# A change to a kernel

A Trainium2 kernel in Tile for eight cores. Each change is traced through the code before it is run; then its result is given, and at the end why.

## The inputs

From the reference program:

~~~python
kernel_name = 'mk_adj_resnorm_d4_adj_r2_878009'
~~~

The reference program's inputs, by name, type and shape, before any split over the cores:

~~~text
x: bfloat16 [64, 128, 256]
adj: bfloat16 [64, 128, 128]
nodemask: bfloat16 [64, 128]
L0_gnn_W1: bfloat16 [512, 256]
L0_gnn_b1: bfloat16 [512]
L0_gnn_gamma: bfloat16 [512]
L0_gnn_beta: bfloat16 [512]
L0_gnn_W2: bfloat16 [256, 512]
L0_gnn_b2: bfloat16 [256]
L1_gnn_W: bfloat16 [256, 256]
L1_gnn_a: bfloat16 [512, 1]
L2_gnn_W: bfloat16 [256, 256]
L2_gnn_b: bfloat16 [256]
L3_gnn_Wqk: bfloat16 [256, 512]
L3_gnn_Wv: bfloat16 [256, 256]
~~~

## The kernel

This version passes the check below.

~~~python
from contextlib import ExitStack
import concourse.bass as bass
from concourse import mybir
_R = ("core_a", "core_b", "hbm")
EPS = 1e-5
NEG = -9e15
def input_shard_spec():
    return {
        "x": (_R, None, None),
        "adj": (_R, None, None),
        "nodemask": (_R, None),
    }
def cV(n, rate=1, ps=0, ptr=0, acc=0):
    return ((62 if ps else 66) + 60 * ptr + n / rate) / 0.96 + 65 * acc
def cS(n, ps=0, ptr=0, acc=0):
    return ((61 if ps else 112) + n) / 1.2 + 93 * (ptr + acc)
def cP(n):
    return 140 + 1.9 * n
def cT(cols, k):
    return cols * 0.6 + 8 * k
class PS:
    def __init__(self, shape, dt):
        self.shape, self.dt, self.t = shape, dt, None
    def __getitem__(self, i):
        return self.t[i]
class Op:
    __slots__ = ("alts", "r", "w", "deps", "succ", "bl", "npred", "t0", "t1", "eng", "fn", "ready", "bias", "idx", "need", "cand", "cost")
class Plan:
    def __init__(self):
        self.ops, self.wr, self.rd, self.bias = [], {}, {}, 0.0
        self.users = {}
    def op(self, r, w, **alts):
        o = Op()
        o.alts = list(alts.items())
        o.r, o.w = [self._k(k) for k in r], [self._k(k) for k in w]
        o.deps, o.succ, o.bias, o.idx = set(), [], self.bias, len(self.ops)
        for t, s in o.r:
            for q, s2 in self.wr.get(id(t), ()):
                if s is None or s2 is None or s == s2:
                    o.deps.add(q)
            self.rd.setdefault(id(t), []).append((o, s))
        for t, s in o.w:
            for q, s2 in self.wr.get(id(t), []) + self.rd.get(id(t), []):
                if q is not o and (s is None or s2 is None or s == s2):
                    o.deps.add(q)
            self.wr.setdefault(id(t), []).append((o, s))
        for t in {id(t): t for t, _ in o.r + o.w}.values():
            if isinstance(t, PS):
                self.users.setdefault(id(t), []).append(o)
        self.ops.append(o)
        return o
    @staticmethod
    def _k(k):
        return k if isinstance(k, tuple) else (k, None)
    LAT = {"T": 260, "V": 140, "S": 140, "P": 140, "D": 2500}
    PRICE = {"V": 0.8, "S": 0.4, "P": 0.1}
    def link(self):
        for o in self.ops:
            for d in o.deps:
                d.succ.append(o)
            o.need = [t for t in {id(t): t for t, _ in o.r + o.w}.values() if isinstance(t, PS)]
            m = min(a[1][0] for a in o.alts)
            o.cand = [(e, c, fn, 0.0 if len(o.alts) == 1 else 0.5 * (c - m) + self.PRICE[e] * c) for e, (c, fn) in o.alts]
        for o in reversed(self.ops):
            c = min(a[1][0] for a in o.alts)
            o.bl = c + max((s.bl + self.LAT.get(o.alts[0][0], 0) for s in o.succ), default=0.0)
    def run(self, stagger, slot, alloc=None, nbanks=8):
        LAT = self.LAT
        free = {}
        bank_free, busy = [0.0] * nbanks, [False] * nbanks
        bank_of, left = {}, {k: len(v) for k, v in self.users.items()}
        for o in self.ops:
            o.npred, o.ready = len(o.deps), 0.0
        avail = [o for o in self.ops if not o.npred]
        end = 0.0
        while avail:
            best = None
            fb = sorted(bank_free[i] for i in range(nbanks) if not busy[i])
            for o in avail:
                base = o.ready
                n = sum(id(t) not in bank_of for t in o.need)
                if n:
                    if len(fb) < n:
                        continue
                    base = max(base, fb[n - 1])
                pr = stagger * o.bias - o.bl
                for e, c, fn, pen in o.cand:
                    s = max(base, free.get(e, 0.0))
                    key = ((s + pen) // slot, pr, o.idx)
                    if best is None or key < best[0]:
                        best = (key, o, e, c, fn, s)
            assert best is not None, "no PSUM bank"
            _, o, e, c, fn, s = best
            for t in o.need:
                if id(t) not in bank_of:
                    i = min((i for i in range(nbanks) if not busy[i]), key=lambda i: bank_free[i])
                    busy[i] = True
                    bank_of[id(t)] = i
                    if alloc:
                        t.t = alloc(t.shape, t.dt, i)
            t1 = s + c
            free[e] = t1
            o.eng, o.cost = e, c
            end = max(end, t1)
            if alloc:
                fn()
            avail.remove(o)
            lat = LAT.get(e, 0)
            for q in o.succ:
                q.npred -= 1
                q.ready = max(q.ready, t1 + lat)
                if not q.npred:
                    avail.append(q)
            for t in o.need:
                left[id(t)] -= 1
                if not left[id(t)]:
                    i = bank_of[id(t)]
                    busy[i] = False
                    bank_free[i] = t1 + lat
        return end
def kernel(tc, ins, outs):
    nc = tc.nc
    f32, bf = mybir.dt.float32, mybir.dt.bfloat16
    A = mybir.AluOpType
    F = mybir.ActivationFunctionType
    X = mybir.AxisListType.X
    V, S, P, T = nc.vector, nc.scalar, nc.gpsimd, nc.tensor
    out = outs[0]
    NG, G = 8, 2
    NB = NG // G
    N = G * 128
    pl = Plan()
    op = pl.op
    with ExitStack() as st:
        sb = st.enter_context(tc.tile_pool(name="sb", bufs=1))
        pp = st.enter_context(tc.tile_pool(name="pp", bufs=1, space=bass.MemoryType.PSUM))
        def tl(shape, dt, name):
            return sb.tile(shape, dt, name=name, tag=name)
        def ps(shape, dt=f32):
            return PS(shape, dt)
        def alloc(shape, dt, i):
            return pp.tile(shape, dt, name=f"ps{i}", tag=f"ps{i}")
        adj0 = tl([128, G, 128], bf, "adj0")
        adjr = tl([128, NG - G, 128], bf, "adjr")
        x0 = tl([128, G, 256], bf, "x0")
        xr = tl([128, NG - G, 256], bf, "xr")
        w1n = tl([128, 4, 256], bf, "w1n")
        w2n = tl([128, 2, 512], bf, "w2n")
        small = tl([24, 128], bf, "small")
        b2B = tl([128, 256], bf, "b2B")
        bgB = tl([128, 256], bf, "bgB")
        wg1 = tl([128, 2, 256], bf, "wg1")
        wg2 = tl([128, 2, 256], bf, "wg2")
        wqk = tl([128, 2, 512], bf, "wqk")
        wv = tl([128, 2, 256], bf, "wv")
        def load(eng, t0, dst, src, key=None):
            q = {nc.sync: "D", nc.scalar: "S", P: "P"}[eng]
            eng.dma_start(out=dst, in_=src)
            return t0
        def ready(key, t):
            o = op([], [key], D0=(t, lambda: None))
            return o
        def arrives(t, *tiles):
            for x_ in tiles:
                o = op([], [x_], **{f"L{len(pl.ops)}": (t, lambda: None)})
        idf = tl([128, 128], f32, "idf")
        P.memset(idf[:], 0.0)
        P.affine_select(out=idf[:], in_=idf[:], compare_op=A.not_equal, fill=1.0, base=0,
                        pattern=[[-1, 128]], channel_multiplier=1)
        warm = tl([128, 1], f32, "warm")
        V.memset(warm[:], 0.0)
        S.activation(out=warm[:], in_=warm[:], func=F.Exp)
        nc.sync.dma_start(out=adj0[:], in_=ins["adj"][0:G].rearrange("g n m -> n g m"))
        nc.scalar.dma_start(out=small[0:4, :], in_=ins["L0_gnn_b1"].rearrange("(c p) -> c p", p=128))
        nc.scalar.dma_start(out=small[4:12, :], in_=ins["nodemask"][:, :])
        nc.sync.dma_start(out=x0[:], in_=ins["x"][0:G].rearrange("g n d -> n g d"))
        P.dma_start(out=small[12:16, :], in_=ins["L0_gnn_gamma"].rearrange("(c p) -> c p", p=128))
        P.dma_start(out=small[16:20, :], in_=ins["L0_gnn_beta"].rearrange("(c p) -> c p", p=128))
        nc.scalar.dma_start(out=small[20:24, :], in_=ins["L1_gnn_a"].rearrange("(c p) o -> c (p o)", p=128))
        nc.sync.dma_start(out=w1n[:], in_=ins["L0_gnn_W1"].rearrange("(c p) d -> p c d", p=128))
        P.dma_start(out=b2B[:], in_=ins["L0_gnn_b2"][:].partition_broadcast(128))
        nc.sync.dma_start(out=adjr[:], in_=ins["adj"][G:NG].rearrange("g n m -> n g m"))
        nc.scalar.dma_start(out=w2n[:], in_=ins["L0_gnn_W2"].rearrange("(c p) d -> p c d", p=128))
        nc.sync.dma_start(out=xr[:], in_=ins["x"][G:NG].rearrange("g n d -> n g d"))
        nc.sync.dma_start(out=wg1[:], in_=ins["L1_gnn_W"].rearrange("(c p) d -> p c d", p=128))
        nc.sync.dma_start(out=wg2[:], in_=ins["L2_gnn_W"].rearrange("(c p) d -> p c d", p=128))
        P.dma_start(out=bgB[:], in_=ins["L2_gnn_b"][:].partition_broadcast(128))
        nc.sync.dma_start(out=wqk[:], in_=ins["L3_gnn_Wqk"].rearrange("(c p) d -> p c d", p=128))
        nc.sync.dma_start(out=wv[:], in_=ins["L3_gnn_Wv"].rearrange("(c p) d -> p c d", p=128))
        arrives(1800, adj0)
        arrives(3000, small, x0)
        arrives(4000, w1n, b2B)
        arrives(5000, w2n)
        arrives(5500, adjr)
        arrives(6500, xr)
        arrives(7000, wg1)
        arrives(8000, wg2, bgB)
        arrives(9000, wqk, wv)
        idb = tl([128, 128], bf, "idb")
        id2 = tl([128, 128], bf, "id2")
        ones = tl([128, 128], bf, "ones")
        nhalf = tl([128, 8], f32, "nhalf")
        cn = tl([128, 1], bf, "cn")
        V.memset(cn[:], -1.0 / 256)
        cm = tl([128, 2, 256], bf, "cm")
        V.tensor_copy(out=idb[:], in_=idf[:])
        V.memset(ones[:], 1.0)
        P.memset(nhalf[:], -0.5)
        V.tensor_scalar(out=id2[:], in0=idf[:], scalar1=2.0, scalar2=None, op0=A.mult)
        P.memset(cm[:], -1.0 / 256)
        for k in range(2):
            V.tensor_scalar(out=cm[:, k, k * 128:(k + 1) * 128], in0=idf[:], scalar1=1.0 / 256, scalar2=None, op0=A.subtract)
        arrives(1000, idf, idb, id2, ones, nhalf, cn)
        arrives(2500, cm)
        smT = tl([128, 24], f32, "smT")
        p = ps([128, 24], bf)
        op([small, idb], [p], T=(60, lambda p=p: T.transpose(p[:], small[:], idb[:24, :24])))
        op([p], [smT], V=(cV(24, 1, 1), lambda p=p: V.tensor_copy(out=smT[:], in_=p[:])))
        B1, MK, GA, BE, AA = 0, 4, 12, 16, 20
        def col(i, n):
            return smT[:, i:i + n]
        def bc(ap, n):
            return ap.unsqueeze(2).to_broadcast([128, ap.shape[1], n])
        def adj_g(b, g):
            return adj0[:, g, :] if b == 0 else adjr[:, (b - 1) * G + g, :]
        def adj_b(b):
            return adj0[:] if b == 0 else adjr[:, (b - 1) * G:b * G, :]
        def x_g(b, g):
            return x0[:, g, :] if b == 0 else xr[:, (b - 1) * G + g, :]
        def x_b(b):
            return x0[:] if b == 0 else xr[:, (b - 1) * G:b * G, :]
        def evac(dst, dkey, src, skey, n, rate=1, r=()):
            op([skey, *r], [dkey], S=(cS(n, 1), lambda: S.copy(out=dst(), in_=src())),
               V=(cV(n, rate, 1), lambda: V.tensor_copy(out=dst(), in_=src())))
        def scaled(dst, src, dkey, pairs, n, r=()):
            dt_, st_, sc_ = dst, src, pairs
            def onP():
                P.tensor_tensor(out=dt_(), in0=st_(), in1=bc(sc_(), n), op=A.mult)
            def onV():
                for g in range(G):
                    V.tensor_scalar(out=dt_()[:, g, :], in0=st_()[:, g, :], scalar1=sc_()[:, g:g + 1], scalar2=None, op0=A.mult)
            op(list(r), [dkey], P=(cP(G * n), onP), V=(G * cV(n, 4, 0, 1), onV))
        idg = idb[:].unsqueeze(1).to_broadcast([128, G, 128])
        AD = [dict() for _ in range(NB)]
        D = [dict() for _ in range(NB)]
        W = {}
        def adj_prep(b):
            src = adj0 if b == 0 else adjr
            pT = ps([128, G, 128], bf)
            def f():
                for g in range(G):
                    T.transpose(pT[:, g, :], adj_g(b, g), idb[:])
            op([src, idb], [pT], T=(cT(N, G), f))
            adjT = tl([128, G, 128], bf, f"adjT{b}")
            HT = tl([128, G, 128], bf, f"HT{b}")
            H = tl([128, G, 128], bf, f"H{b}")
            op([pT], [HT], V=(cV(N, 2, 1), lambda: V.tensor_scalar(out=HT[:], in0=pT[:], scalar1=0.0, scalar2=None, op0=A.not_equal)))
            evac(lambda: adjT[:], adjT, lambda: pT[:], pT, N, 2)
            op([src], [H], V=(cV(N, 4), lambda: V.tensor_scalar(out=H[:], in0=adj_b(b), scalar1=0.0, scalar2=None, op0=A.not_equal)))
            pc = ps([128, 2, G])
            def f():
                for g in range(G):
                    T.matmul(pc[:, 0, g:g + 1], H[:, g, :], ones[:, 0:1], start=True, stop=True)
                    T.matmul(pc[:, 1, g:g + 1], HT[:, g, :], adjT[:, g, 0:1], start=True, stop=True)
            op([H, HT, adjT, ones], [pc], T=(2 * G * 40, f))
            mx = tl([128, 2, G], f32, f"mx{b}")
            rc = tl([128, 2, G], f32, f"rc{b}")
            Dn = tl([128, G], f32, f"Dn{b}")
            op([pc], [mx], V=(cV(4, 1, 1), lambda: V.tensor_scalar(out=mx[:], in0=pc[:], scalar1=1.2e-38, scalar2=None, op0=A.max)))
            op([mx], [rc], V=(cV(16), lambda: V.reciprocal(out=rc[:], in_=mx[:])))
            op([pc, rc], [Dn], V=(cV(4, 1, 1), lambda: V.scalar_tensor_tensor(
                out=Dn[:], in0=pc[:, 1, :], scalar=0.0, in1=rc[:, 1, :], op0=A.is_gt, op1=A.mult)))
            HBT = tl([128, G, 128], bf, f"HBT{b}")
            HD = tl([128, G, 128], bf, f"HD{b}")
            scaled(lambda: HBT[:], lambda: HT[:], HBT, lambda: rc[:, 0, :], 128, [HT, rc])
            scaled(lambda: HD[:], lambda: H[:], HD, lambda: Dn[:], 128, [H, Dn])
            pH = ps([128, G, 128], bf)
            def f():
                for g in range(G):
                    T.transpose(pH[:, g, :], HD[:, g, :], idb[:])
            op([HD, idb], [pH], T=(cT(N, G), f))
            HDT = tl([128, G, 128], bf, f"HDT{b}")
            evac(lambda: HDT[:], HDT, lambda: pH[:], pH, N, 2)
            pP = ps([128, G, 128])
            def f():
                for g in range(G):
                    T.matmul(pP[:, g, :], HBT[:, g, :], HDT[:, g, :], start=True, stop=True)
            op([HBT, HDT], [pP], T=(cT(N, G), f))
            PT = tl([128, G, 128], bf, f"PT{b}")
            evac(lambda: PT[:], PT, lambda: pP[:], pP, N)
            AD[b].update(adjT=adjT, HT=HT, PT=PT)
        def adj_prep2(b):
            d = AD[b]
            adjT, HT = d["adjT"], d["HT"]
            nm = tl([128, G, 128], bf, f"nm{b}")
            AT = tl([128, G, 128], bf, f"AT{b}")
            op([adjT], [nm], V=(cV(N, 4), lambda: V.tensor_scalar(out=nm[:], in0=adjT[:], scalar1=0.5, scalar2=NEG, op0=A.is_le, op1=A.mult)))
            op([HT, idb], [AT], V=(cV(N, 2), lambda: V.tensor_tensor(out=AT[:], in0=HT[:], in1=idg, op=A.max)))
            pd = ps([128, G])
            def f():
                for g in range(G):
                    T.matmul(pd[:, g:g + 1], AT[:, g, :], ones[:, 0:1], start=True, stop=True)
            op([AT, ones], [pd], T=(80, f))
            deg = tl([128, G], f32, f"deg{b}")
            dinv = tl([128, G], f32, f"dinv{b}")
            sqd = tl([128, G], f32, f"sqd{b}")
            evac(lambda: deg[:], deg, lambda: pd[:], pd, G)
            op([deg, nhalf], [dinv], P=(700, lambda: P.tensor_tensor(out=dinv[:], in0=deg[:], in1=nhalf[:, 0:G], op=A.pow)))
            op([deg, dinv], [sqd], V=(cV(G), lambda: V.tensor_tensor(out=sqd[:], in0=deg[:], in1=dinv[:], op=A.mult)))
            ATd = tl([128, G, 128], bf, f"ATd{b}")
            dS = tl([128, G, 128], bf, f"dS{b}")
            aM = tl([128, G, 128], bf, f"aM{b}")
            scaled(lambda: ATd[:], lambda: AT[:], ATd, lambda: dinv[:], 128, [AT, dinv])
            def onP():
                P.tensor_tensor(out=dS[:], in0=idg, in1=bc(sqd[:], 128), op=A.mult)
            def onV():
                for g in range(G):
                    V.tensor_scalar(out=dS[:, g, :], in0=idb[:], scalar1=sqd[:, g:g + 1], scalar2=None, op0=A.mult)
            op([idb, sqd], [dS], P=(cP(N), onP), V=(G * cV(128, 4, 0, 1), onV))
            scaled(lambda: aM[:], lambda: adjT[:], aM, lambda: col(MK + b * G, G), 128, [adjT, smT])
            d.update(nm=nm, dinv=dinv, ATd=ATd, dS=dS, aM=aM)
        def prep_L0a():
            w1T = tl([128, 2, 512], bf, "w1T")
            for k in range(2):
                p = ps([128, 512], bf)
                def f(p=p, k=k):
                    for c in range(4):
                        T.transpose(p[:, c * 128:(c + 1) * 128], w1n[:, c, k * 128:(k + 1) * 128], idb[:])
                op([w1n, idb], [p], T=(cT(512, 4), f))
                evac(lambda k=k: w1T[:, k, :], (w1T, k), lambda p=p: p[:], p, 512, 2)
            W["w1T"] = w1T
        def prep_L0b():
            w2T = tl([128, 4, 256], bf, "w2T")
            for h in range(2):
                p = ps([128, 2, 256], bf)
                def f(p=p, h=h):
                    for i in range(2):
                        for k in range(2):
                            T.transpose(p[:, i, k * 128:(k + 1) * 128], w2n[:, k, (2 * h + i) * 128:(2 * h + i + 1) * 128], idb[:])
                op([w2n, idb], [p], T=(cT(512, 4), f))
                evac(lambda h=h: w2T[:, 2 * h:2 * h + 2, :], (w2T, h), lambda p=p: p[:], p, 512, 2)
            gr = tl([128, 8, 128], bf, "gr")
            onesg = ones[:].unsqueeze(1).to_broadcast([128, 4, 128])
            def f():
                P.tensor_tensor(out=gr[:, 0:4, :], in0=onesg, in1=bc(col(GA, 4), 128), op=A.mult)
                P.tensor_tensor(out=gr[:, 4:8, :], in0=onesg, in1=bc(col(BE, 4), 128), op=A.mult)
            def f2():
                for c in range(8):
                    V.tensor_scalar(out=gr[:, c, :], in0=ones[:], scalar1=col(GA + c, 1), scalar2=None, op0=A.mult)
            op([smT, ones], [gr], P=(2 * cP(512), f), V=(8 * cV(128, 4, 0, 1), f2))
            pm = ps([128, 2, 256])
            def f():
                for j in range(2):
                    for c in range(4):
                        T.matmul(pm[:, j, :], gr[:, 4 * j + c, :], w2T[:, c, :], start=(c == 0), stop=(c == 3))
            op([gr, w2T], [pm], T=(cT(2048, 8), f))
            w2x = tl([128, 4, 264], bf, "w2x")
            bwB = tl([128, 256], bf, "bwB")
            wm = tl([128, 256], f32, "wm")
            op([pm], [wm], S=(cS(256, 1), lambda: S.mul(out=wm[:], in_=pm[:, 0, :], mul=1.0 / 512)))
            op([pm], [bwB], S=(cS(256, 1), lambda: S.copy(out=bwB[:], in_=pm[:, 1, :])))
            op([], [(w2x, "m")], P=(200, lambda: P.memset(w2x[:, :, 256:264], 1.0 / 512)))
            for c in range(4):
                op([w2T, smT, wm], [(w2x, c)], V=(cV(256, 1, 0, 1), lambda c=c: V.scalar_tensor_tensor(
                    out=w2x[:, c, 0:256], in0=w2T[:, c, :], scalar=col(GA + c, 1), in1=wm[:], op0=A.mult, op1=A.subtract)))
            b2h = tl([128, 256], bf, "b2h")
            op([b2B], [b2h], V=(cV(256, 4), lambda: V.tensor_scalar(out=b2h[:], in0=b2B[:], scalar1=0.5, scalar2=None, op0=A.mult)))
            W.update(w2x=w2x, bwB=bwB, b2h=b2h)
        def prep_L1():
            p = ps([128, 2, 256], bf)
            def f(p=p):
                for o_ in range(2):
                    for k in range(2):
                        T.transpose(p[:, o_, k * 128:(k + 1) * 128], wg1[:, k, o_ * 128:(o_ + 1) * 128], idb[:])
            op([wg1, idb], [p], T=(cT(512, 4), f))
            wgT = tl([128, 2, 256], bf, "wgT")
            evac(lambda: wgT[:], wgT, lambda p=p: p[:], p, 512, 2)
            ar = tl([128, 4, 128], bf, "ar")
            onesg = ones[:].unsqueeze(1).to_broadcast([128, 4, 128])
            op([smT, ones], [ar], P=(cP(512), lambda: P.tensor_tensor(out=ar[:], in0=onesg, in1=bc(col(AA, 4), 128), op=A.mult)))
            p2 = ps([128, 2, 2, 128])
            def f():
                for k in range(2):
                    for j in range(2):
                        for o_ in range(2):
                            T.matmul(p2[:, k, j, :], wgT[:, o_, k * 128:(k + 1) * 128], ar[:, 2 * j + o_, :], start=(o_ == 0), stop=(o_ == 1))
            op([wgT, ar], [p2], T=(cT(1024, 8), f))
            war = tl([128, 2, 2, 128], bf, "war")
            evac(lambda: war[:], war, lambda: p2[:], p2, 512)
            W["war"] = war
        def prep_L3():
            wqT = tl([128, 4, 256], bf, "wqT")
            for h in range(2):
                p = ps([128, 2, 256])
                def f(p=p, h=h):
                    for i in range(2):
                        c = 2 * h + i
                        for k in range(2):
                            T.matmul(p[:, i, :], wqk[:, k, c * 128:(c + 1) * 128], cm[:, k, :], start=(k == 0), stop=(k == 1))
                op([wqk, cm], [p], T=(cT(1024, 4), f))
                evac(lambda h=h: wqT[:, 2 * h:2 * h + 2, :], (wqT, h), lambda p=p: p[:], p, 512)
            pm = ps([128, 2, 256])
            def f():
                for k in range(2):
                    for c in range(2):
                        T.matmul(pm[:, k, :], wqT[:, c, k * 128:(k + 1) * 128], wqT[:, 2 + c, :], start=(c == 0), stop=(c == 1))
            op([wqT], [pm], T=(cT(1024, 4), f))
            M = tl([128, 2, 256], bf, "M")
            op([pm], [M], S=(cS(512, 1), lambda: S.mul(out=M[:], in_=pm[:], mul=1.0 / 16)),
               V=(cV(512, 1, 1), lambda: V.tensor_scalar(out=M[:], in0=pm[:], scalar1=1.0 / 16, scalar2=None, op0=A.mult)))
            pt = ps([128, 2, 256])
            def f():
                for o_ in range(2):
                    for k in range(2):
                        T.matmul(pt[:, o_, :], wv[:, k, o_ * 128:(o_ + 1) * 128], cm[:, k, :], start=(k == 0), stop=(k == 1))
            op([cm, wv], [pt], T=(cT(1024, 4), f))
            wvT = tl([128, 2, 256], bf, "wvT")
            evac(lambda: wvT[:], wvT, lambda: pt[:], pt, 512)
            pv = ps([128, 2, 256])
            def f():
                for k in range(2):
                    for o_ in range(2):
                        T.matmul(pv[:, k, :], wvT[:, o_, k * 128:(k + 1) * 128], cm[:, o_, :], start=(o_ == 0), stop=(o_ == 1))
            op([cm, wvT], [pv], T=(cT(1024, 4), f))
            wvc = tl([128, 2, 256], bf, "wvc")
            evac(lambda: wvc[:], wvc, lambda: pv[:], pv, 512)
            W.update(M=M, wvc=wvc)
        def ln_stats(b, tag, src, skey, psum):
            stt = tl([128, G, 6], f32, f"st_{tag}{b}")
            mv = tl([128, G, 2], f32, f"mv_{tag}{b}")
            for g in range(G):
                op([skey(g)], [(stt, g)], V=(cV(256, 1, psum), lambda g=g: V.bn_stats(out=stt[:, g, :], in_=src(g))))
            for g in range(G):
                op([(stt, g)], [(mv, g)], V=(75, lambda g=g: V.bn_aggr(out=mv[:, g, :], in_=stt[:, g, :])))
            return mv
        def rstd_of(b, tag, var, key):
            r = tl([128, G], f32, f"r_{tag}{b}")
            ve = tl([128, G], f32, f"ve_{tag}{b}")
            def f():
                P.tensor_scalar(out=ve[:], in0=var(), scalar1=EPS, scalar2=None, op0=A.add)
                P.tensor_tensor(out=r[:], in0=ve[:], in1=nhalf[:, 0:G], op=A.pow)
            op([key, nhalf], [r], P=(900, f))
            return r
        def transposed(b, tag, x):
            p = ps([128, 2, G, 128], bf)
            for g in range(G):
                def f(g=g):
                    for k in range(2):
                        T.transpose(p[:, k, g, :], x[:, g, k * 128:(k + 1) * 128], idb[:])
                op([(x, g), idb], [(p, g)], T=(cT(256, 2), f))
            xT = tl([128, 2, N], bf, f"xT_{tag}{b}")
            evac(lambda: xT[:], xT, lambda: p[:].rearrange("p k g n -> p k (g n)"), p, 2 * N, 2)
            return xT
        def L0(b):
            d, ad = D[b], AD[b]
            PT = ad["PT"]
            xk = x0 if b == 0 else xr
            b2h, w1T, w2x, bwB = W["b2h"], W["w1T"], W["w2x"], W["bwB"]
            xb = tl([128, G, 256], bf, f"xb{b}")
            b2g = b2h[:].unsqueeze(1).to_broadcast([128, G, 256])
            op([xk, b2h], [xb], P=(cP(512), lambda: P.tensor_tensor(out=xb[:], in0=x_b(b), in1=b2g, op=A.add)),
               V=(cV(512, 2), lambda: V.tensor_tensor(out=xb[:], in0=x_b(b), in1=b2g, op=A.add)))
            p1 = ps([128, 2, G, 128])
            def f():
                for k in range(2):
                    for g in range(G):
                        T.matmul(p1[:, k, g, :], x_g(b, g)[:, k * 128:(k + 1) * 128], PT[:, g, :], start=True, stop=True)
            op([xk, PT], [p1], T=(cT(512, 4), f))
            t1 = tl([128, 2, N], bf, f"t1{b}")
            evac(lambda: t1[:], t1, lambda: p1[:].rearrange("p k g n -> p k (g n)"), p1, 512)
            rT = tl([128, 4, N], bf, f"rT{b}")
            for h in range(2):
                p = ps([128, 2, N])
                for i in range(2):
                    c = 2 * h + i
                    def f(p=p, c=c, i=i):
                        for k in range(2):
                            T.matmul(p[:, i, :], w1T[:, k, c * 128:(c + 1) * 128], t1[:, k, :], start=(k == 0), stop=(k == 1))
                    op([w1T, t1], [(p, i)], T=(cT(2 * N, 2), f))
                for i in range(2):
                    c = 2 * h + i
                    op([(p, i), smT], [(rT, c)],
                       S=(cS(N, 1, 1), lambda p=p, c=c, i=i: S.activation(out=rT[:, c, :], in_=p[:, i, :], func=F.Relu, bias=col(B1 + c, 1))),
                       V=(cV(N, 1, 1, 1), lambda p=p, c=c, i=i: V.tensor_scalar(
                           out=rT[:, c, :], in0=p[:, i, :], scalar1=col(B1 + c, 1), scalar2=0.0, op0=A.add, op1=A.max)))
            hv = tl([128, G], f32, f"hv{b}")
            e2 = tl([128, G], f32, f"e2{b}")
            junk = tl([128, G, 128], bf, f"gj{b}")
            qs = []
            for g in range(G):
                p = ps([128, 512])
                def f(p=p, g=g):
                    for c in range(4):
                        T.matmul(p[:, 264:392], rT[:, c, g * 128:(g + 1) * 128], rT[:, c, g * 128:(g + 1) * 128],
                                 start=(c == 0), stop=(c == 3))
                    for c in range(4):
                        T.matmul(p[:, 0:257], rT[:, c, g * 128:(g + 1) * 128], w2x[:, c, 0:257], start=(c == 0), stop=(c == 3))
                op([rT, w2x], [p], T=(cT(4 * 385, 8), f))
                op([p, idf], [(e2, g), (junk, g)], V=(cV(128, 1, 1, 0, 1), lambda p=p, g=g: V.scalar_tensor_tensor(
                    out=junk[:, g, :], in0=p[:, 264:392], scalar=1.0 / 512, in1=idf[:], op0=A.mult, op1=A.mult,
                    accum_out=e2[:, g:g + 1])))
                op([p, (e2, g)], [(hv, g)], V=(130, lambda p=p, g=g: V.scalar_tensor_tensor(
                    out=hv[:, g:g + 1], in0=p[:, 256:257], scalar=p[:, 256:257], in1=e2[:, g:g + 1],
                    op0=A.mult, op1=A.subtract, reverse1=True)))
                qs.append(p)
            rh = rstd_of(b, "h", lambda: hv[:], hv)
            v = tl([128, G, 256], bf, f"v0{b}")
            for g in range(G):
                op([qs[g], rh], [(v, g)],
                   S=(cS(256, 1, 1), lambda g=g: S.activation(out=v[:, g, :], in_=qs[g][:, 0:256], func=F.Copy, scale=rh[:, g:g + 1])),
                   V=(cV(256, 1, 1, 1), lambda g=g: V.tensor_scalar(
                       out=v[:, g, :], in0=qs[g][:, 0:256], scalar1=rh[:, g:g + 1], scalar2=None, op0=A.mult)))
            y = ps([128, G, 256])
            for g in range(G):
                def f(g=g):
                    T.matmul(y[:, g, :], PT[:, g, :], bwB[:], start=True, stop=False)
                    T.matmul(y[:, g, :], id2[:], xb[:, g, :], start=False, stop=False)
                    T.matmul(y[:, g, :], PT[:, g, :], v[:, g, :], start=False, stop=True)
                op([PT, bwB, xb, id2, (v, g)], [(y, g)], T=(cT(768, 3), f))
            mv = ln_stats(b, "l0", lambda g: y[:, g, :], lambda g: (y, g), 1)
            r = rstd_of(b, "l0", lambda: mv[:, :, 1], mv)
            nmr = tl([128, G], f32, f"nmr{b}")
            op([mv, r], [nmr], V=(cV(G), lambda: V.scalar_tensor_tensor(out=nmr[:], in0=mv[:, :, 0], scalar=-1.0, in1=r[:], op0=A.mult, op1=A.mult)))
            x1 = tl([128, G, 256], bf, f"x1{b}")
            for g in range(G):
                op([(y, g), mv, r, nmr], [(x1, g)],
                   S=(cS(256, 1, 2), lambda g=g: S.activation(
                       out=x1[:, g, :], in_=y[:, g, :], func=F.Identity, scale=r[:, g:g + 1], bias=nmr[:, g:g + 1])),
                   V=(cV(256, 1, 1, 2), lambda g=g: V.tensor_scalar(
                       out=x1[:, g, :], in0=y[:, g, :], scalar1=mv[:, g, 0:1], scalar2=r[:, g:g + 1], op0=A.subtract, op1=A.mult)))
            d["x1"] = x1
        def L1(b):
            d, ad = D[b], AD[b]
            x1, war, nm = d["x1"], W["war"], ad["nm"]
            xT = transposed(b, "1", x1)
            p = ps([128, G, 128])
            def f():
                pf = p[:].rearrange("p a b -> p (a b)")
                for k in range(2):
                    T.matmul(pf, war[:, k, 0, :], xT[:, k, :], start=(k == 0), stop=False)
                T.matmul(pf, idb[:], nm[:].rearrange("p a b -> p (a b)"), start=False, stop=False)
                for g in range(G):
                    for k in range(2):
                        T.matmul(p[:, g, :], xT[:, k, g * 128:(g + 1) * 128], war[:, k, 1, :], start=False,
                                 stop=(g == G - 1 and k == 1))
            op([war, xT, nm, idb], [p], T=(cT(3 * N + 4 * 128, 7), f))
            sc = tl([128, G, 128], f32, f"sc{b}")
            op([p], [sc], S=(cS(N, 1), lambda: S.copy(out=sc[:], in_=p[:])))
            mxn = tl([128, G], f32, f"mxn{b}")
            op([p], [mxn], V=(cV(N, 1, 1), lambda: V.tensor_reduce(out=mxn[:], in_=p[:], axis=X, op=A.max, negate=True)))
            nmx = tl([128, G], f32, f"nmx{b}")
            op([mxn], [nmx], V=(cV(G), lambda: V.scalar_tensor_tensor(
                out=nmx[:], in0=mxn[:], scalar=0.2, in1=mxn[:], op0=A.mult, op1=A.min)))
            e = tl([128, G, 128], f32, f"e{b}")
            op([sc], [e], V=(cV(N), lambda: V.scalar_tensor_tensor(out=e[:], in0=sc[:], scalar=0.2, in1=sc[:], op0=A.mult, op1=A.max)))
            at = tl([128, G, 128], bf, f"at{b}")
            sm = tl([128, G], f32, f"sm{b}")
            for g in range(G):
                op([e, nmx], [(at, g), (sm, g)], S=(cS(128, 0, 1, 1), lambda g=g: S.activation(
                    out=at[:, g, :], in_=e[:, g, :], func=F.Exp, bias=nmx[:, g:g + 1], accum_out=sm[:, g:g + 1])))
            rs = tl([128, G], f32, f"rs{b}")
            op([sm], [rs], V=(cV(16), lambda: V.reciprocal(out=rs[:], in_=sm[:])))
            wh = tl([128, G, 256], bf, f"wh{b}")
            pw = ps([128, G, 256])
            def f():
                for g in range(G):
                    for k in range(2):
                        T.matmul(pw[:, g, :], xT[:, k, g * 128:(g + 1) * 128], wg1[:, k, :], start=(k == 0), stop=(k == 1))
            op([xT, wg1], [pw], T=(cT(4 * 256, 4), f))
            for g in range(G):
                op([pw, rs], [(wh, g)],
                   S=(cS(256, 1, 1), lambda g=g: S.activation(out=wh[:, g, :], in_=pw[:, g, :], func=F.Copy, scale=rs[:, g:g + 1])),
                   V=(cV(256, 1, 1, 1), lambda g=g: V.tensor_scalar(
                       out=wh[:, g, :], in0=pw[:, g, :], scalar1=rs[:, g:g + 1], scalar2=None, op0=A.mult)))
            ph = ps([128, G, 256])
            for g in range(G):
                op([(at, g), (wh, g)], [(ph, g)], T=(cT(256, 1), lambda g=g: T.matmul(ph[:, g, :], at[:, g, :], wh[:, g, :], start=True, stop=True)))
            ex = tl([128, G, 256], bf, f"ex{b}")
            mn = tl([128, G, 256], bf, f"mn{b}")
            em = tl([128, G, 256], bf, f"em{b}")
            t = tl([128, G, 256], bf, f"t1r{b}")
            op([ph], [ex], S=(cS(512, 1), lambda: S.activation(out=ex[:], in_=ph[:], func=F.Exp)))
            op([ex], [mn], V=(cV(512, 4), lambda: V.tensor_scalar(out=mn[:], in0=ex[:], scalar1=1.0, scalar2=-1.0, op0=A.min, op1=A.add)))
            op([mn, x1], [em], V=(cV(512, 2), lambda: V.tensor_tensor(out=em[:], in0=mn[:], in1=x1[:], op=A.add)),
               P=(cP(512), lambda: P.tensor_tensor(out=em[:], in0=mn[:], in1=x1[:], op=A.add)))
            op([ph, em], [t], V=(cV(512, 1, 1), lambda: V.scalar_tensor_tensor(
                out=t[:], in0=ph[:], scalar=0.0, in1=em[:], op0=A.max, op1=A.add)))
            mv = ln_stats(b, "l1", lambda g: t[:, g, :], lambda g: t, 0)
            r = rstd_of(b, "l1", lambda: mv[:, :, 1], mv)
            x2 = tl([128, G, 256], bf, f"x2{b}")
            for g in range(G):
                op([t, mv, r], [(x2, g)], V=(cV(256, 4, 0, 2), lambda g=g: V.tensor_scalar(
                    out=x2[:, g, :], in0=t[:, g, :], scalar1=mv[:, g, 0:1], scalar2=r[:, g:g + 1], op0=A.subtract, op1=A.mult)))
            d["x2"] = x2
        def L2(b):
            d, ad = D[b], AD[b]
            x2, ATd, dS, dinv = d["x2"], ad["ATd"], ad["dS"], ad["dinv"]
            p2 = ps([128, 2, G, 128])
            for g in range(G):
                def f(g=g):
                    for k in range(2):
                        T.matmul(p2[:, k, g, :], x2[:, g, k * 128:(k + 1) * 128], ATd[:, g, :], start=True, stop=True)
                op([(x2, g), ATd], [(p2, g)], T=(cT(256, 2), f))
            t2 = tl([128, 2, N], bf, f"t2{b}")
            evac(lambda: t2[:], t2, lambda: p2[:].rearrange("p k g n -> p k (g n)"), p2, 512)
            pa = ps([128, G, 256])
            th = tl([128, G, 256], bf, f"th{b}")
            t3 = tl([128, G, 256], bf, f"t3{b}")
            for g in range(G):
                def f(g=g):
                    T.matmul(pa[:, g, :], dS[:, g, :], bgB[:], start=True, stop=False)
                    for k in range(2):
                        T.matmul(pa[:, g, :], t2[:, k, g * 128:(g + 1) * 128], wg2[:, k, :], start=False, stop=(k == 1))
                op([dS, bgB, t2, wg2], [(pa, g)], T=(cT(768, 3), f))
            for g in range(G):
                op([(pa, g), dinv], [(th, g)], S=(cS(256, 1, 1), lambda g=g: S.activation(
                    out=th[:, g, :], in_=pa[:, g, :], func=F.Tanh, scale=dinv[:, g:g + 1])))
            op([th, x2], [t3], V=(cV(512, 2), lambda: V.tensor_tensor(out=t3[:], in0=th[:], in1=x2[:], op=A.add)),
               P=(cP(512), lambda: P.tensor_tensor(out=t3[:], in0=th[:], in1=x2[:], op=A.add)))
            d.update(t3=t3)
        oT = [tl([128, G, 256], bf, f"o{b}") for b in range(NB)]
        OUT = object()
        every = [tl([128, 8, G, 256], bf, f"every{b}") for b in range(NB)]
        ov = out[:, :, :].rearrange("(r b g) n f -> b n r g f", r=8, b=NB)
        def L3(b):
            d, ad = D[b], AD[b]
            t3, aM = d["t3"], ad["aM"]
            M, wvc = W["M"], W["wvc"]
            rb = tl([128, G], bf, f"rb{b}")
            rm = tl([128, G], f32, f"rm{b}")
            ve = tl([128, G], f32, f"ve{b}")
            xT = transposed(b, "3", t3)
            pm = ps([128, G])
            def f():
                for g in range(G):
                    for k in range(2):
                        T.matmul(pm[:, g:g + 1], xT[:, k, g * 128:(g + 1) * 128], cn[:, 0:1], start=(k == 0), stop=(k == 1))
            op([xT, cn], [pm], T=(4 * 40, f))
            nm3 = tl([128, G], f32, f"nm3{b}")
            evac(lambda: nm3[:], nm3, lambda: pm[:], pm, G)
            vs3 = tl([128, G], f32, f"vs3{b}")
            r3 = tl([128, G], f32, f"r3{b}")
            v3 = tl([128, G], f32, f"v3{b}")
            sq = tl([128, G, 256], bf, f"sq{b}")
            for g in range(G):
                op([t3, nm3], [(sq, g), (vs3, g)], S=(cS(256, 0, 1, 1), lambda g=g: S.activation(
                    out=sq[:, g, :], in_=t3[:, g, :], func=F.Square, bias=nm3[:, g:g + 1], accum_out=vs3[:, g:g + 1])))
            def f():
                P.tensor_scalar(out=v3[:], in0=vs3[:], scalar1=1.0 / 256, scalar2=EPS, op0=A.mult, op1=A.add)
                P.tensor_tensor(out=r3[:], in0=v3[:], in1=nhalf[:, 0:G], op=A.pow)
            op([vs3, nhalf], [r3, v3], P=(900, f))
            op([r3], [rb], V=(cV(G), lambda: V.tensor_copy(out=rb[:], in_=r3[:])), P=(150, lambda: P.tensor_copy(out=rb[:], in_=r3[:])))
            op([r3, smT], [rm], P=(160, lambda: P.tensor_tensor(out=rm[:], in0=r3[:], in1=col(MK + b * G, G), op=A.mult)))
            op([v3], [ve], P=(160, lambda: P.tensor_scalar(out=ve[:], in0=v3[:], scalar1=EPS, scalar2=None, op0=A.mult)))
            pq = ps([128, 2, N])
            def f():
                for k in range(2):
                    for j in range(2):
                        T.matmul(pq[:, k, :], M[:, j, k * 128:(k + 1) * 128], xT[:, j, :], start=(j == 0), stop=(j == 1))
            op([M, xT], [pq], T=(cT(4 * N, 4), f))
            qT = tl([128, 2, N], bf, f"qT{b}")
            evac(lambda: qT[:], qT, lambda: pq[:], pq, 512)
            pg = ps([128, G, 128])
            def f():
                for g in range(G):
                    for k in range(2):
                        T.matmul(pg[:, g, :], xT[:, k, g * 128:(g + 1) * 128], qT[:, k, g * 128:(g + 1) * 128],
                                 start=(k == 0), stop=(k == 1))
            op([xT, qT], [pg], T=(cT(512, 4), f))
            pr = tl([128, G, 128], bf, f"pr{b}")
            op([pg, aM], [pr], V=(cV(N, 1, 1), lambda: V.tensor_tensor(out=pr[:], in0=pg[:], in1=aM[:], op=A.mult)))
            pw = ps([128, G])
            def f():
                for g in range(G):
                    T.matmul(pw[:, g:g + 1], pr[:, g, :], rb[:, g:g + 1], start=True, stop=True)
            op([pr, rb], [pw], T=(80, f))
            w = tl([128, G], f32, f"w{b}")
            op([pw, rm], [w], V=(cV(G, 1, 1), lambda: V.tensor_tensor(out=w[:], in0=pw[:], in1=rm[:], op=A.mult)))
            pt = ps([G, 128])
            op([w, idf], [pt], T=(350, lambda: T.transpose(pt[:], w[:], idf[:])))
            mxn = tl([G, 1], f32, f"wmx{b}")
            op([pt], [mxn], V=(cV(128, 1, 1), lambda: V.tensor_reduce(out=mxn[:], in_=pt[:], axis=X, op=A.max, negate=True)))
            we = tl([G, 128], f32, f"we{b}")
            ws = tl([G, 1], f32, f"ws{b}")
            op([pt, mxn], [we, ws], S=(cS(128, 1, 1, 1), lambda: S.activation(out=we[:], in_=pt[:], func=F.Exp, bias=mxn[:], accum_out=ws[:])))
            wr = tl([G, 1], f32, f"wr{b}")
            op([ws], [wr], V=(cV(16), lambda: V.reciprocal(out=wr[:], in_=ws[:])))
            wn = tl([G, 128], f32, f"wn{b}")
            op([we, wr], [wn], V=(cV(128, 2, 0, 1), lambda: V.tensor_scalar(out=wn[:], in0=we[:], scalar1=wr[:], scalar2=None, op0=A.mult)))
            pa = ps([128, G])
            op([wn, idf], [pa], T=(250, lambda: T.transpose(pa[:], wn[:], idf[:G, :G])))
            al = tl([128, G], f32, f"al{b}")
            evac(lambda: al[:], al, lambda: pa[:], pa, G)
            u = tl([128, G, 256], bf, f"u{b}")
            pv = ps([128, G, 256])
            def f():
                for g in range(G):
                    for k in range(2):
                        T.matmul(pv[:, g, :], xT[:, k, g * 128:(g + 1) * 128], wvc[:, k, :], start=(k == 0), stop=(k == 1))
            op([xT, wvc, wn], [pv], T=(cT(1024, 4), f))
            for g in range(G):
                op([pv, al, t3], [(u, g)], V=(cV(256, 1, 1, 1), lambda g=g: V.scalar_tensor_tensor(
                    out=u[:, g, :], in0=pv[:, g, :], scalar=al[:, g:g + 1], in1=t3[:, g, :], op0=A.mult, op1=A.add)))
            vsu = tl([128, G], f32, f"vsu{b}")
            for g in range(G):
                op([(u, g), nm3], [(sq, g), (vsu, g)], S=(cS(256, 0, 1, 1), lambda g=g: S.activation(
                    out=sq[:, g, :], in_=u[:, g, :], func=F.Square, bias=nm3[:, g:g + 1], accum_out=vsu[:, g:g + 1])))
            vf = tl([128, G], f32, f"vf{b}")
            r = tl([128, G], f32, f"rf{b}")
            op([ve, vsu], [vf], V=(cV(G), lambda: V.scalar_tensor_tensor(
                out=vf[:], in0=vsu[:], scalar=1.0 / 256, in1=ve[:], op0=A.mult, op1=A.add)))
            op([vf, nhalf], [r], P=(700, lambda: P.tensor_tensor(out=r[:], in0=vf[:], in1=nhalf[:, 0:G], op=A.pow)))
            o = oT[b]
            for g in range(G):
                op([(u, g), nm3, r], [(o, g)], V=(cV(256, 4, 0, 2), lambda g=g: V.tensor_scalar(
                    out=o[:, g, :], in0=u[:, g, :], scalar1=nm3[:, g:g + 1], scalar2=r[:, g:g + 1], op0=A.add, op1=A.mult)))
            def send():
                inc = cc.remote_dma_broadcast_einops(every[b][:], o[:], remote_sem=cc.sems[b], repeat="R p g f -> S p R g f")
                cc.wait_inc(cc.sems[b], inc, acquire=[every[b][:]])
            op([o], [every[b]], P=(3000, send))
            for g in range(G):
                op([every[b]], [(ov, b, g)[0:2] if False else (OUT, (b, g))], D=(1600, lambda: None))
        with tc.collective(replica_groups=[list(range(8))], shared_outs=[e[:] for e in every], sems=NB) as cc:
            adj_prep(0)
            prep_L0a()
            prep_L0b()
            L0(0)
            adj_prep2(0)
            prep_L1()
            L1(0)
            L2(0)
            prep_L3()
            L3(0)
            for b in range(1, NB):
                pl.bias = float(b)
                adj_prep(b)
                L0(b)
                adj_prep2(b)
                L1(b)
                L2(b)
                L3(b)
            pl.link()
            best = min((pl.run(sg, sl), sg, sl) for sg in (0.0, 3000.0, 6000.0, 9000.0, 12000.0) for sl in (1.0, 100.0, 250.0))
            with tc.manual_schedule():
                pl.run(best[1], best[2], alloc)
            print(best, {e: round(sum(o.cost for o in pl.ops if o.eng == e)) for e in "TVSPD"})
        for b in range(NB):
            for g in range(G):
                (nc.sync, nc.scalar)[g % 2].dma_start(out=ov[b][:, :, g, :], in_=every[b][:, :, g, :])
~~~

## The check

Each version is built for the chip and then run in the instruction-level simulator with its race detector on. The run must end, and the outputs must be finite and agree with the reference within bounds. A version can fail by a data race, a semaphore race, a deadlock, NaN or inf, wrong values, a read of memory that it has not written, or a refusal by the build. The simulator fills memory that was never written with NaN and refuses most reads of bytes that still belong to an earlier tile. Tile gives a tile its slot at its first write; tiles of one tag take their slots in the order in which the code first writes them, while other ready work may be reordered; a deadlock over slots is found when the kernel is built. The race detector takes semaphore waits and drains, with what follows from them, as order. Queue order serves between TensorE's matmuls and transposes, except in the row-tile case below; on another engine it does not order a compute instruction's write after an earlier compute instruction's read, whatever the distance. It also counts as data races, when nothing orders them, two engines on one PSUM bank and 32-partition quadrant, reads included; two matmuls from different row tiles of one tiling mode into one bank and quadrant; and two Pool instructions in which different Q7 cores both read or both write the same 16 partitions, the cores being counted from each operand's start partition. A wait on an engine's compute instruction covers its earlier compute instructions. Most reads of SBUF or PSUM bytes last written under another tensor's name are refused, padding included.

## Change 1, to the kernel above

~~~diff
--- before.py
+++ after.py
@@ -1,6 +1,7 @@
 from contextlib import ExitStack
 import concourse.bass as bass
 from concourse import mybir
+from concourse.libnrt import PhysicalAddress, get_dma_mask_from_physical, logical_to_physical_core_id
 _R = ("core_a", "core_b", "hbm")
 EPS = 1e-5
 NEG = -9e15
@@ -620,7 +621,7 @@
             d.update(t3=t3)
         oT = [tl([128, G, 256], bf, f"o{b}") for b in range(NB)]
         OUT = object()
-        every = [tl([128, 8, G, 256], bf, f"every{b}") for b in range(NB)]
+        every = [tl([128, 7, G, 256], bf, f"every{b}") for b in range(NB)]
         ov = out[:, :, :].rearrange("(r b g) n f -> b n r g f", r=8, b=NB)
         def L3(b):
             d, ad = D[b], AD[b]
@@ -715,11 +716,34 @@
                 op([(u, g), nm3, r], [(o, g)], V=(cV(256, 4, 0, 2), lambda g=g: V.tensor_scalar(
                     out=o[:, g, :], in0=u[:, g, :], scalar1=nm3[:, g:g + 1], scalar2=r[:, g:g + 1], op0=A.add, op1=A.mult)))
             def send():
-                inc = cc.remote_dma_broadcast_einops(every[b][:], o[:], remote_sem=cc.sems[b], repeat="R p g f -> S p R g f")
-                cc.wait_inc(cc.sems[b], inc, acquire=[every[b][:]])
-            op([o], [every[b]], P=(3000, send))
-            for g in range(G):
-                op([every[b]], [(ov, b, g)[0:2] if False else (OUT, (b, g))], D=(1600, lambda: None))
+                total = 0
+                for arm in tc.SwitchCoreId([mybir.EngineType.Pool]):
+                    rank = arm.logical % 8
+                    root = arm.logical - rank
+                    if rank:
+                        dst, mask = route(arm, rank)
+                        cc.remote_dma(every[b][:, rank - 1], o[:], remote_sem=cc.sems[b], pid=dst.pnc, routing_id=dst.rid,
+                                      dma_engine_mask=mask)
+                    else:
+                        cc.wait_entry_barrier(synchronizes=[every[b][:]])
+                        total = sum(bin(route(arm, r)[1]).count("1") for r in range(1, 8))
+                        cc.wait_inc(cc.sems[b], total, acquire=[every[b][:]])
+            def store(g):
+                nc.sync.dma_start(out=ov[b][:, 1:8, g, :], in_=every[b][:, :, g, :])
+            def store_own():
+                nc.sync.dma_start(out=ov[b][:, 0, :, :], in_=o[:])
+            arr = object()
+            op([o], [(OUT, (b, "own"))], D=(200, store_own))
+            op([o], [arr], P=(300, send))
+            op([arr], [every[b]], **{f"L{b}": (1500, lambda: None)})
+            for g in range(G):
+                op([every[b]], [(OUT, (b, g))], D=(1400, lambda g=g: store(g)))
+        def route(arm, r):
+            root = arm.logical - arm.logical % 8
+            node = arm.node_id_4
+            src = logical_to_physical_core_id(root + r, node)
+            dst = logical_to_physical_core_id(root, node)
+            return PhysicalAddress.from_phys(dst), get_dma_mask_from_physical(src, dst)
         with tc.collective(replica_groups=[list(range(8))], shared_outs=[e[:] for e in every], sems=NB) as cc:
             adj_prep(0)
             prep_L0a()
@@ -744,6 +768,3 @@
             with tc.manual_schedule():
                 pl.run(best[1], best[2], alloc)
             print(best, {e: round(sum(o.cost for o in pl.ops if o.eng == e)) for e in "TVSPD"})
-        for b in range(NB):
-            for g in range(G):
-                (nc.sync, nc.scalar)[g % 2].dma_start(out=ov[b][:, :, g, :], in_=every[b][:, :, g, :])
~~~

### Trace

1. Hunks in order.
 - The import adds `PhysicalAddress`, `get_dma_mask_from_physical` and `logical_to_physical_core_id`.
 - `every[b]` shrinks from [128, 8, G, 256] to [128, 7, G, 256], for four tiles b = 0..3 with tags `every0`..`every3`.
 - `send()` loses the broadcast and its wait. It gains a Pool switch over core ids, a `cc.remote_dma` per non-zero rank, and an entry barrier plus `wait_inc` for rank 0. It touches `cc.sems[b]`.
 - `store`, `store_own`, the key `arr`, a pseudo-op on `L{b}` and `route` are new.
 - The final loop of stores on sync and scalar is removed. All stores now go on sync, inside the schedule.

2. Shapes and space. `every[b]` goes from 8·2·256·2 = 8192 bytes per partition to 7168, so SBUF use falls. `ov` has axes b n r g f, so `ov[b][:, 1:8, g, :]` is [128, 7, 256]. `every[b][:, :, g, :]` is also [128, 7, 256]. `ov[b][:, 0, :, :]` is [128, 2, 256], as is `o[:]`. The remote destination `every[b][:, rank - 1]` is [128, 2, 256] for rank 1..7, giving indices 0..6. All are in bounds. Rank r lands at index r-1 and is stored at output row r, which is the right row on rank 0.

3. Planner. Is `arr = object()` a legal key? `_k` yields (arr, None), and dependencies use `id(t)`; `arr` stays alive because `o.w` holds it. The chain is `o` → `send` (writes `arr`) → pseudo-op (writes `every[b]`) → `store(g)`. `(OUT, (b, "own"))` and `(OUT, (b, 0))` are two-element tuples with unequal second parts, so no false edge appears. The engine name `L0` repeats one from `arrives`, which only shifts a modelled time. `cand` takes 0.0 when there is one alternative, so the missing `PRICE` entries for `L` and `D` are never read. The planner runs without a missing key.

4. Closures. `lambda g=g: store(g)` binds g, and `b` is the parameter of `L3`, so each call keeps its own. `route` is defined after `L3` but before any `send()` runs, because `fn()` is called only when `alloc` is set, inside `manual_schedule`. The name resolves.

5. Order of local `o`. `op([o, ...])` follows both writes `(o, 0)` and `(o, 1)`. `store_own` and the remote DMA read `o`, and nothing writes `o` again. The stores to `out` touch rows 0 and 1..7 separately, so they do not overlap. Issuing from sync is a plain copy, which the Trainium skill's DMA page assigns to HWDGE.

6. Semaphore count. On rank 0, `total = sum(bin(route(arm, r)[1]).count("1") for r in range(1, 8))` counts the engines in seven masks, and `wait_inc(cc.sems[b], total, ...)` waits for the whole. Each sender passes its own mask from the same `route(arm, rank)`, where `src` is root + rank and `dst` is root. With equal node ids both sides compute the same masks. Could the wait be met early? The DMA page says each participating engine posts its increment after its data, and that only the full count means all has landed. If the remote form posts one per mask engine, the full sum needs every part. `cc.sems[b]` is one per batch, so b = 0 and b = 1 do not share a count. How `remote_dma` increments is not printed.

7. Entry barrier. Does a sender write before rank 0 is ready? Only the rank 0 arm calls `wait_entry_barrier`. The sender's own wait, if any, lies inside `cc.remote_dma`, which is not printed. Rank 0 never writes `every[b]` locally, so there is no local write that an early arrival could overwrite. This stays open on an unseen line, without a shown fault.

8. Deadlock. Pool on rank 0 waits at `send` for b = 0 for seven peers. The peers' arms have no `wait_inc` at their `send`; apart from any wait inside `cc.remote_dma`, they issue and go on. Sync carries input loads, issued first, and then stores. A store that waits for arrivals holds only later stores, and no compute waits on a store. No cycle is visible.

9. Now the non-zero ranks. Which lines write `every[b]` on rank 3, for instance? Before the change, the eight cores' broadcasts together filled all eight slots of every core's `every[b]`. Now each `remote_dma` has `pid=dst.pnc`, where `dst = logical_to_physical_core_id(root, node)`. All seven transfers therefore go to rank 0. On rank 3 there is no memset, no local write and no arrival: its bytes of `every0`..`every3` are never written.

10. Do ranks 1..7 read them? `SwitchCoreId([mybir.EngineType.Pool])` covers only Pool, and only the body of `send()`. `store(g)` is outside it: `nc.sync.dma_start(out=ov[b][:, 1:8, g, :], in_=every[b][:, :, g, :])` is issued on all eight cores. The pseudo-op writing `every[b]` does `lambda: None`, so it supplies order in the plan and no bytes. On rank 3 the first trip (b = 0, g = 0) copies [128, 7, 256] of unwritten SBUF into `out`, the middle trip (b = 2, g = 0) the same, and the last (b = 3, g = 1) the same. The simulator fills those bytes with NaN, so seven cores' outputs hold NaN in rows 1..7. This holds on every schedule.

11. Row 0 on those ranks. `store_own` writes `ov[b][:, 0]` whatever the rank, so rank 3 places its own graphs at row 0. That is finite but wrong for a full copy of the result. Rank 0 alone has a complete, correct `out`.

12. Could this be harmless? Only if the check reads `out` from rank 0 alone and tolerates a DMA that carries NaN elsewhere. The lines that choose which core's output is compared are not printed. The passing code delivered the whole output on every core.

13. Weighing. The certain fault is step 10: ranks 1..7 store bytes that no one wrote. It is met at the first `store(0)` on a non-zero rank and shows as NaN in that core's output. The wrong row 0 of step 11 ranks after it. The unseen barrier and increment rules are only possible faults. The forecast is non-finite output, with a real chance of passing if only rank 0's output counts, since rank 0's path closes at `wait_inc(..., acquire=[every[b][:]])`.

Verdict before the run: it produces NaN or inf (chance of passing: 40 in 100).

### Result

The version read memory that it had not written, or went out of bounds.

~~~text
concourse.bass_interp.WorkerFailure: Worker process crashed during simulation: 4 (exit code 1), 7 (exit code 1)
Worker 4 raised RuntimeError: Attempt to read data for sbuf tensor every0_157 (id: 32) accessed memory that's uninitialized
(The other workers' errors are in this exception's `raised`, and on stderr.)
~~~

## Why change 1 failed

Another version passed the same check. Against the failing version:

~~~diff
--- before.py
+++ after.py
@@ -717,7 +717,7 @@
                     out=o[:, g, :], in0=u[:, g, :], scalar1=nm3[:, g:g + 1], scalar2=r[:, g:g + 1], op0=A.add, op1=A.mult)))
             def send():
                 total = 0
-                for arm in tc.SwitchCoreId([mybir.EngineType.Pool]):
+                for arm in tc.SwitchCoreId([mybir.EngineType.Pool, mybir.EngineType.SP]):
                     rank = arm.logical % 8
                     root = arm.logical - rank
                     if rank:
@@ -728,16 +728,19 @@
                         cc.wait_entry_barrier(synchronizes=[every[b][:]])
                         total = sum(bin(route(arm, r)[1]).count("1") for r in range(1, 8))
                         cc.wait_inc(cc.sems[b], total, acquire=[every[b][:]])
+                        store_own()
+                        for g in range(G):
+                            store(g)
             def store(g):
                 nc.sync.dma_start(out=ov[b][:, 1:8, g, :], in_=every[b][:, :, g, :])
             def store_own():
                 nc.sync.dma_start(out=ov[b][:, 0, :, :], in_=o[:])
             arr = object()
-            op([o], [(OUT, (b, "own"))], D=(200, store_own))
+            op([o], [(OUT, (b, "own"))], D=(200, lambda: None))
             op([o], [arr], P=(300, send))
             op([arr], [every[b]], **{f"L{b}": (1500, lambda: None)})
             for g in range(G):
-                op([every[b]], [(OUT, (b, g))], D=(1400, lambda g=g: store(g)))
+                op([every[b]], [(OUT, (b, g))], D=(1400, lambda: None))
         def route(arm, r):
             root = arm.logical - arm.logical % 8
             node = arm.node_id_4
~~~

The message names `every0` on worker 4, uninitialized; workers 4 and 7 crashed. Logical core 3 gives rank 3, and the new `send()` pushes every non-zero rank's `o` with `pid=dst.pnc`, where `dst = logical_to_physical_core_id(root, node)`. So only rank 0 receives into `every[b]`. The old broadcast filled all cores.

The readers were left outside the switch: `op([every[b]], ..., D=(1400, lambda g=g: store(g)))` issues `nc.sync.dma_start(... in_=every[b][:, :, g, :])` on all eight cores. The planner's writer of `every[b]` runs `lambda: None`. Only the rank 0 arm announces `total`; the join pads the other arms, so rank 3 does not hang but reads bytes nobody wrote, likely at the first store of b = 0.

The repair adds `mybir.EngineType.SP` to the switch, calls `store_own()` and `store(g)` in the rank 0 arm, and turns the outer ops into `lambda: None`. That cures it: ranks 1 to 7 no longer read `every[b]`.

The rule is the check's: a `dma_start` may not read unwritten SBUF. On a chip (not run) those cores would copy leftover SBUF bytes to their `out`; whether anything uses that is not printed, so harm is unclear.

The trace in hindsight. The cause was right, the way it shows was not. Steps 9 and 10 decided it.

Step 10 is false in "so seven cores' outputs hold NaN": the simulator refused the read at worker 4, before any output was compared. Step 13 repeats it ("shows as NaN in that core's output") and gives "a real chance of passing if only rank 0's output counts"; the read is refused whichever output is compared.

Step 8 is too wide in "Pool on rank 0 waits at `send`" if it means the wait for the arrivals: `cc.wait_inc` by default holds no engine; later accesses of `every[b]` wait.

Step 12's doubt is partly settled: the passing version stores from rank 0 only. Step 11's extra `store_own` on other ranks is gone there. Steps 6 and 7 rested on the unprinted `remote_dma`; the pass raises no fault there.

To carry over. When a broadcast to all cores becomes a send to one root, check that every read of the receive buffer is inside the root's arm too, on the engine that issues it.
